# A change to a kernel

A Trainium2 kernel in raw Bass. Each change is traced through the code before it is run; then its result is given, and at the end why.

## The inputs

From the reference program:

~~~python
kernel_name = 'mk_xattn_ffn_d1_seqx_r8_6a6c9f'
~~~

The reference program's inputs, by name, type and shape:

~~~text
x: float32 [16, 256, 128]
ctx_1024: float32 [16, 1601, 128]
mask_BxS2_ik0: int32 [16, 1601]
L0_xattn_Wq: float32 [128, 128]
L0_xattn_bq: float32 [128]
L0_xattn_Wk: float32 [128, 128]
L0_xattn_bk: float32 [128]
L0_xattn_Wv: float32 [128, 128]
L0_xattn_bv: float32 [128]
L0_ffn_norm_scale: float32 [128]
L0_ffn_w_router: float32 [8, 128]
L0_ffn_w_up: float32 [8, 512, 128]
L0_ffn_w_down: float32 [8, 128, 256]
~~~

## The kernel

This version passes the check below. Parts that the changes do not touch are left out, as marked.

~~~python
from contextlib import ExitStack
import concourse.bass as bass
from concourse import mybir
F32 = mybir.dt.float32
F32R = mybir.dt.float32r
I32 = mybir.dt.int32
U32 = mybir.dt.uint32
ALU = mybir.AluOpType
ACT = mybir.ActivationFunctionType
AX = mybir.AxisListType
P = 128
LN_EPS = 1e-5
# ... lines 13 to 16 left out
BANK = 512
def wait(eng, sem, value):
    if not isinstance(value, int) or value > 0:
        eng.wait_ge(sem, value)
def xattn_moe(nc, x, ctx_rows, ctx_cols, mask, wq_t, wk_t, wv, bq, bk, bv, norm_scale, w_router_t,
              w_up_t, w_down_t, out):
    B, SQ, D = x.shape
    SK = ctx_rows.shape[1]
    E, _, H2 = w_up_t.shape
    H = H2 // 2
    QT = SQ // P
    UNITS = B * QT
# ... lines 29 to 37 left out
    SCALE = float(D) ** -0.5
    assert D == P and QT == 2 and B % 2 == 0 and B >= 6 and GROUPS == 4 and CW <= BANK and TAIL < P and HC == 2 and E == 8
    PAIRS = B // 2
    RING = 4
    TOP_K = 2
    FIRST_UNITS = UNITS * 3 // 4
    PHASES = 2
    NB = TOP_K * UNITS + E - 1
    FULL = TOP_K * FIRST_UNITS - E + 1
    COVERED = FULL + 2 * (E - 1) + 1
    SEGMENTS = 3 * E
    REGION = (UNITS + 1) * P
    ROWS = E * REGION + (E - 1) * P
    W = D + 2
    KEPT = 8
    FILLS = 2 * E - 1
    XR = 12
# ... lines 55 to 68 stand in the diff
    out_tiles = out.rearrange("b (p t) d -> p b t d", t=QT)
    rows_in = nc.dram_tensor("rows_in", [ROWS, W], F32, kind="Internal").ap()
    parts = nc.dram_tensor("parts", [TOP_K * TOK + FILLS * P, D], F32, kind="Internal").ap()
    part_tiles = parts[0:TOP_K * TOK].rearrange("(p u c) d -> p u c d", p=P, c=TOP_K)
    mbias_dram = nc.dram_tensor("mbias_dram", [B, SK], F32, kind="Internal").ap()
    st = ExitStack()
    with st:
        def sb(name, shape, dt=F32):
            return st.enter_context(nc.sbuf_tensor(name, shape, dt))
        def sem(name):
            return st.enter_context(nc.semaphore(name))
        wqt_sb = sb("wqt_sb", [P, D])
        wqk_sb = sb("wqk_sb", [P, D])
        side_sb = sb("side_sb", [P, 1])
        wqbk_rows = sb("wqbk_rows", [P, D + 1])
        xn1_wqbk = sb("xn1_wqbk", [P, QT, D + 1])
# ... lines 85 to 101 left out
        x_in = sb("x_in", [P, 2, QT, D])
        xn1 = sb("xn1", [P, 2, QT, D + 1])
# ... lines 104 to 111 left out
        qbk = sb("qbk", [P, 2, QT])
        st1 = sb("st1", [P, QT, 6])
        mv1 = sb("mv1", [P, QT, 2])
        ve1 = sb("ve1", [P, QT])
        rstd1 = sb("rstd1", [P, QT])
        attention = sb("attention", [P, max(SKE + 2 * SK + KT * P, ROOM * TOP_K * D)])
# ... lines 118 to 146 left out
        hot = sb("hot", [P, TOP_K, UNITS, E])
        both = sb("both", [P, UNITS, E], F32R)
        seen = sb("seen", [P, UNITS + 1, E], F32R)
        kept = sb("kept", [P, KEPT, TOP_K, W])
        base_all = sb("base_all", [P, UNITS, D])
        place = sb("place", [P, TOP_K, UNITS], I32)
        spot_k = sb("spot_k", [P, TOP_K, 2, E])
        place_f = sb("place_f", [P, TOP_K, 2])
        ones = sb("ones", [P, P])
        before = sb("before", [P, P])
# ... lines 157 to 160 left out
        limit_i = sb("limit_i", [P, E, UNITS], I32)
        limit = sb("limit", [P, E, UNITS])
        regions_i = sb("regions_i", [P, SEGMENTS + 1], I32)
        regions = sb("regions", [P, SEGMENTS + 1])
        count_i = sb("count_i", [P, NB], I32)
        count_f = sb("count_f", [P, NB])
        filled = sb("filled", [P, E, UNITS])
        reached = sb("reached", [P, 3, E])
        segments = sb("segments", [P, SEGMENTS])
        starts = sb("starts", [P, SEGMENTS + 1])
        begins = sb("begins", [P, SEGMENTS + 1])
        offsets = sb("offsets", [P, SEGMENTS + 1])
        jump = sb("jump", [P, SEGMENTS])
        past = sb("past", [P, max(FULL * E, (NB - FULL) * SEGMENTS)])
        turns = sb("turns", [P, FULL])
        owner_f = sb("owner_f", [P, FULL])
        start_f = sb("start_f", [P, FULL])
        ends_f = sb("ends_f", [P, PHASES, E])
        row_end = sb("row_end", [P, E], I32)
# ... lines 180 to 187 stand in the diff
        got = attention[:, 0:ROOM * TOP_K * D].rearrange("p (u c d) -> p u c d", u=ROOM, c=TOP_K)
        ps = st.enter_context(nc.psum_tensor("ps", [P, 8, BANK], F32))
        ps_scores = ps[:, 0:SCORE_CHUNKS, 0:CW]
        ps_turn = ps[:, 4:6, :]
        ps_o = ps[:, 6, :]
        ps_misc = ps[:, 7, :]
        RANK = 384
        s_consts_qk = sem("query_key_consts_loaded")
        s_consts = sem("other_consts_loaded")
        s_wdn = sem("down_weights_loaded")
        s_wup = sem("up_weights_loaded")
        s_wup_high = sem("up_weights_high")
        s_wup_low = sem("up_weights_low")
        s_mbias = [sem(f"mbias_loaded{j}") for j in range(2)]
# ... lines 202 to 209 left out
        s_stored = sem("stored")
# ... lines 211 to 214 left out
        s_got = [sem(f"parts_loaded{n}") for n in range(UNITS // CH)]
# ... lines 216 to 236 left out
        s_up = sem("up_ready")
# ... lines 238 to 246 left out
        s_xt_high = sem("block_turned_high")
# ... lines 248 to 274 left out
        s_xn2 = sem("xn2_ready")
        s_lg = sem("logits_read")
        s_top = sem("top_ready")
        s_sd = sem("sdiff_ready")
        s_topf = sem("top_f_ready")
        s_den = sem("den_ready")
        s_w1 = sem("gate1_ready")
        s_gates = sem("gates_ready")
        s_sg = sem("sg_ready")
        s_h = sem("h_ready")
        s_y2 = sem("block_result_ready")
        s_plan = sem("dispatch_step")
        s_place = sem("places_ready")
        s_hot = sem("choices_marked")
        s_spot = sem("spots_marked")
        s_summed = sem("spots_summed")
        s_owner = sem("owners_ready")
        s_part = sem("choices_summed")
        s_final = sem("result_ready")
        block = st.enter_context(nc.Block())
        def is_unit(u):
            return not isinstance(u, int) or 0 <= u < UNITS
        def is_block(m):
            return not isinstance(m, int) or 0 <= m < NB
        def run(eng, slot, before_steps, step):
            for u in range(UNITS - 1):
                slot(u // 4, u % 4)
            before_steps()
            for m in range(NB + 3):
                step(m)
# ... lines 305 to 310 stand in the diff
        @block.sync
        def _(sp):
            def load(i, j):
                b = 2 * i + j
                wait(sp, s_xn1, b - 1)
                wait(sp, s_xb, b - 1)
                sp.dma_start(x_in[:, j], x_tiles[b]).then_inc(s_x[j], 16)
                wait(sp, s_ctxt_low, b)
                sp.dma_start(ctxt_in[:], ctx_cols[b]).then_inc(s_ctxt, 16)
                if isinstance(i, int) and b == 0:
                    sp.wait_ge(s_mstore, 16)
                wait(sp, s_max, QT * (b - 1))
                sp.dma_start(mbias[:, j, 0:SK], mbias_dram[b].partition_broadcast(P)).then_inc(s_mbias[j], 16)
                wait(sp, s_pv, QT * (b - 1))
# ... lines 325 to 327 left out
            def load_expert(e):
                wait(sp, s_wup_low, e)
                sp.dma_start(wup_in[:].unsqueeze(1), w_up_t[bass.ds(e, 1)].rearrange("e d h -> d e h")).then_inc(s_wup, 16)
# ... lines 331 to 335 left out
            load(0, 0)
            for dst, src in ((wv_sb[:], wv), (wr_in[:], w_router_t), (bv_rows[:], bv.partition_broadcast(P)),
                             (norm_col[:], norm_scale)):
                sp.dma_start(dst, src).then_inc(s_consts, 16)
            load(0, 1)
            load_expert(0)
            for b in range(2, B):
                load(b // 2, b % 2)
                if b % 2 == 1:
                    load_expert(b // 2)
            end_regs = [sp.alloc_register(f"row_end{e}") for e in range(E)]
            start_regs = [sp.alloc_register(f"start_row{k}") for k in range(CH)]
            def fill_rest():
                sp.wait_ge(s_filler, 2)
                sp.dma_start(rows_in[E * REGION:ROWS].rearrange("(n p) w -> p n w", p=P), filler[:, E:FILLS]).then_inc(s_fill, 16)
            def fill_end(e):
                if e == 0:
                    sp.wait_ge(s_owner, 2)
                    sp.load(end_regs, row_end[0:1])
                row = sp.snap(end_regs[e], min_val=0, max_val=E * REGION - P)
                sp.dma_start(rows_in[bass.ds(row, P)], filler[:, e]).then_inc(s_fill, 16)
            def scattered(units):
                for r in range(KEPT):
                    sp.wait_ge(s_scat[r], 16 * TOP_K * len(range(r, units, KEPT)))
            def load_block(m):
                k = m % CH
                if m == 0:
                    sp.wait_ge(s_owner, 1)
                    scattered(FIRST_UNITS)
                if m == FULL:
                    sp.wait_ge(s_fill, 16 * (E + 1))
                    scattered(UNITS)
                if k == 0 or m == FULL:
                    n = min(CH - k, (FULL if m < FULL else NB) - m)
                    sp.load(start_regs[k:k + n], start_row[0:1, m:m + n])
                sent(sp, m - XR)
                row = sp.snap(start_regs[k], min_val=0, max_val=ROWS - P)
                sp.dma_start(blk_x[:, m % XR], rows_in[bass.ds(row, P)]).then_inc(s_blk[m % XR], 16)
            def load_parts(u, n):
                done = COVERED if u < FIRST_UNITS else NB
                if u in (0, FIRST_UNITS):
                    for m in range(done - XR, done):
                        sent(sp, m)
                if u == 0:
                    sp.wait_ge(s_exp, UNITS)
# ... lines 381 to 405 stand in the diff
        def _(pool):
            def make_xb(i, j):
                b = 2 * i + j
                pool.wait_ge(s_x[j], 16 * (i + 1))
                wait(pool, s_base, QT * (b - 1))
                wait(pool, s_xn2, QT * (b - 1))
                for t in range(QT):
                    last = pool.tensor_tensor(x1[:, 2 * j + t], x_in[:, j, t], bv_rows[:], ALU.add)
                last.then_inc(s_xb, 1)
            def rstd_of_x(i, j):
                pool.wait_ge(s_ve1, 2 * i + j + 1)
                wait(pool, s_xn1, 2 * i + j)
                pool.tensor_tensor(rstd1[:], ve1[:], minus_half[:], ALU.pow).then_inc(s_rs1, 1)
            def slot_first(i, k):
# ... lines 420 to 426 left out
            def slot_second(i, k):
                u = 4 * i + k
                if is_unit(u - 1):
# ... lines 430 to 436 left out
                    pool.tensor_tensor(shift2[:, j], rstd2[:, j], minus_mean[:].broadcast_to([P, 2]), ALU.mult)
                    pool.tensor_tensor(scale2[:, j], rstd2[:, j, 0:1], ones[:, 0:1], ALU.add).then_inc(s_coef, 1)
            def count_batch(b):
                at = 2 * b
                us = slice(2 * b, 2 * b + 2)
                pool.wait_ge(s_hot, 2 * b + 2)
                pool.tensor_tensor(both[:, us], hot[:, 0, us], hot[:, 1, us], ALU.add).then_inc(s_both, 1)
                pool.wait_ge(s_both, b + 1)
                for n in range(2):
                    wait(pool, s_seen, 2 * b + n)
                    pool.tensor_tensor(seen[:, at + n + 1], seen[:, at + n].bitcast(F32), both[:, 2 * b + n].bitcast(F32),
                                       ALU.add).then_inc(s_seen, 1)
            def name_results(b):
                r = 2 * b % KEPT
                pool.wait_ge(s_xn2, 2 * b + 2)
                pool.iota(kept[:, r:r + 2, :, D].bitcast(I32), pattern=[[TOP_K, 2], [1, TOP_K]], base=2 * b * TOP_K,
                          channel_multiplier=TOP_K * UNITS).then_inc(s_ids, 1)
# ... lines 454 to 480 left out
            pool.memset(ones[:], 1.0).then_inc(s_tables, 1)
            pool.iota(count_i[:], pattern=[[1, NB]], base=0, channel_multiplier=0).then_inc(s_tables, 1)
            pool.iota(region_i[:], pattern=[[REGION // P, E]], base=0, channel_multiplier=0).then_inc(s_tables, 1)
            pool.iota(limit_i[:], pattern=[[REGION, E], [P, UNITS]], base=0, channel_multiplier=0).then_inc(s_tables, 1)
            pool.iota(regions_i[:, 0:SEGMENTS], pattern=[[0, 3], [REGION, E]], base=0,
                      channel_multiplier=0).then_inc(s_tables, 1)
            pool.iota(regions_i[:, SEGMENTS:SEGMENTS + 1], pattern=[[0, 1]], base=E * REGION,
                      channel_multiplier=0).then_inc(s_tables, 1)
            pool.memset(starts[:], 0.0).then_inc(s_tables, 1)
            pool.memset(begins[:], 0.0).then_inc(s_tables, 1)
# ... lines 491 to 494 left out
            pool.affine_select(out=before[:], in_=ones[:], compare_op=ALU.is_gt, fill=0.0, base=0,
                               pattern=[[1, P]], channel_multiplier=-1).then_inc(s_tables, 1)
            pool.tensor_copy(count_f[:], count_i[:]).then_inc(s_tables, 1)
            pool.tensor_copy(ones_r[:], ones[:]).then_inc(s_tables, 1)
            pool.tensor_copy(seen[:, 0], region_i[:]).then_inc(s_tables, 1)
            pool.tensor_copy(limit[:], limit_i[:]).then_inc(s_tables, 1)
            pool.tensor_copy(regions[:], regions_i[:]).then_inc(s_tables, 1)
# ... lines 502 to 505 left out
            def slot(u):
# ... lines 507 to 522 left out
            for u in range(UNITS - 1):
                slot(u)
            for u, m in enumerate(LATE_SLOTS):
                if m < 3:
                    slot(UNITS - 1 + u)
            for m in range(NB):
                if m + 3 in LATE_SLOTS:
                    slot(UNITS - 1 + LATE_SLOTS.index(m + 3))
                if m + 2 == LATE_SLOTS[3]:
                    name_results(B - 1)
                    for n in range(2):
                        scatter(TOP_K * (UNITS - 3) + n)
                if m == LAST_RANK:
                    for n in range(2 * TOP_K):
                        scatter(TOP_K * (UNITS - 2) + n)
                send_result(m)
        @block.scalar
        def _(act):
# ... lines 541 to 545 left out
            def prep_xt(i, j):
# ... lines 547 to 549 left out
                act.activation(xt_sb[:], ps_misc[:, 0:SQ], ACT.Copy).then_inc(s_xtc, 1)
            def norm_unit(u):
# ... lines 552 to 554 left out
                act.activation(kept[:, u % KEPT, :, 0:D], x1[:, u % RING:u % RING + 1].broadcast_to([P, TOP_K, D]),
                               ACT.Identity, bias=shift2[:, u % 2, 1:2], scale=rstd2[:, u % 2, 1:2]).then_inc(s_xn2, 1)
            def add_skip(u):
                act.activation(base_all[:, u], x1[:, u % RING], ACT.Identity, bias=shift2[:, u % 2, 0:1],
# ... lines 559 to 566 left out
            def slot(i, k):
# ... lines 568 to 574 left out
                if is_unit(u - 2):
                    act.wait_ge(s_rt, u - 1)
                    wait(act, s_logits, u - 3)
                    act.activation(xnt[:, k % 2], ps_misc[:, 0:P], ACT.Copy).then_inc(s_rtc, 1)
                    add_skip(u - 2)
                wait(act, s_pv, min(u, UNITS) if isinstance(u, int) else u)
                for g in range(GROUPS - 1):
                    if is_unit(u):
                        act.wait_ge(s_turned, GROUPS * u + g + 1)
                        act.activation(probs_t[:, g * BANK:(g + 1) * BANK], ps_turn[:, g % 2],
                                       ACT.Copy).then_inc(s_pt_act, 1)
# ... lines 586 to 589 left out
                if is_unit(u):
                    act.wait_ge(s_pv, u + 1)
                    wait(act, s_attn, u - 1)
                    act.activation(o_t[:, k % 2], ps_o[:, 0:P], ACT.Copy).then_inc(s_ot, 1)
# ... lines 594 to 599 left out
            def split_ctxt(i, j):
                b = 2 * i + j
                act.wait_ge(s_ctxt, 16 * (b + 1))
                wait(act, s_scores, QT * (b - 1))
                act.activation(ctxt_high[:, j, 0:SK], ctxt_in[:], ACT.Copy).then_inc(s_ctxt_high, 1)
            def split_up_weights(e):
                act.wait_ge(s_wup, 16 * (e + 1))
                if e == 0:
                    act.wait_ge(s_consts, N_CONSTS)
                act.activation(wup_high[:, bass.ds(e, 1)], wup_in[:].unsqueeze(1), ACT.Copy,
                               scale=norm_col[:]).then_inc(s_wup_high, 1)
            prep_xt(0, 0)
            split_ctxt(0, 0)
            exp_unit(0, 0)
# ... lines 614 to 628 stand in the diff
                    act.activation(hid_t[:, m % 2], ps[:, 4 + m % 2, 0:HC * P], ACT.Copy).then_inc(s_htc, 1)
                if is_block(m - 3):
                    n = m - 3
                    act.wait_ge(s_down, n + 1)
# ... lines 633 to 639 stand in the diff
                dve.memset(spare[:, n:n + 1], 0.0)
            def ln1_stats(i, j):
                dve.wait_ge(s_x[j], 16 * (i + 1))
                for t in range(QT):
                    last = dve.bn_stats(st1[:, t], x_in[:, j, t])
                last.then_inc(s_st1, 1)
            def ln1_moments(i, j):
                dve.wait_ge(s_st1, 2 * i + j + 1)
                take_waits(0)
                for t in range(QT):
                    last = dve.bn_aggr(mv1[:, t], st1[:, t])
                last.then_inc(s_mv1, 1)
            def ln1_var(i, j):
                dve.wait_ge(s_mv1, 2 * i + j + 1)
                dve.tensor_scalar(ve1[:], mv1[:, :, 1], LN_EPS, None, ALU.add).then_inc(s_ve1, 1)
            def ln1_norm(i, j):
# ... lines 656 to 658 left out
                for t in range(QT):
                    last = dve.tensor_scalar(xn1[:, j, t, 0:D], x_in[:, j, t], mv1[:, t, 0:1], rstd1[:, t:t + 1],
                                             ALU.subtract, ALU.mult)
                last.then_inc(s_xn1, 1)
            def prep_gt(i, j):
                b = 2 * i + j
                dve.wait_ge(s_gt, b + 1)
                wait(dve, s_scores, QT * (b - 1))
                dve.tensor_scalar(gt_high[:, j], ps_misc[:, 0:SQ], side_sb[:, 0:1], None, ALU.add).then_inc(s_gth, 1)
                dve.wait_ge(s_gth, b + 1)
                dve.scalar_tensor_tensor(gt_low[:, j], ps_misc[:, 0:SQ], side_sb[:, 0:1], gt_high[:, j].bitcast(F32),
                                         ALU.add, ALU.subtract).then_inc(s_gtc, 1)
            def query_bias(i, j):
                b = 2 * i + j
                dve.wait_ge(s_xn1, b + 1)
                wait(dve, s_ebias, QT * (b - 1))
                take_waits(5)
                for t in range(QT):
                    last = dve.tensor_tensor_reduce(out=xn1_wqbk[:, t], in0=xn1[:, j, t], in1=wqbk_rows[:], scale=1.0, scalar=0.0,
                                                    op0=ALU.mult, op1=ALU.add, accum_out=qbk[:, j, t:t + 1])
                last.then_inc(s_qbk, 1)
            def maximum(i, k):
# ... lines 681 to 686 left out
                dve.tensor_tensor_reduce(out=scores.rearrange("p (c w) -> p c w", c=SCORE_CHUNKS), in0=ps_scores,
                                         in1=mbias[:, j].rearrange("p (c w) -> p c w", c=SCORE_CHUNKS), scale=1.0,
                                         scalar=LOWEST, op0=ALU.add, op1=ALU.max,
                                         accum_out=smax[:, k:k + 1]).then_inc(s_max, 1)
            def bias_sum(i, k):
# ... lines 692 to 695 left out
                dve.tensor_scalar(smax2[:, k:k + 1], smax[:, k:k + 1], qbk[:, j, k % 2:k % 2 + 1], -SCALE, ALU.add,
                                  ALU.mult).then_inc(s_max2, 1)
            def bias(i, k):
                u = 4 * i + k
                dve.wait_ge(s_max2, u + 1)
                dve.scalar_tensor_tensor(ebias[:, k:k + 1], qbk[:, k // 2, k % 2:k % 2 + 1], SCALE, smax2[:, k:k + 1],
                                         ALU.mult, ALU.add).then_inc(s_ebias, 1)
# ... lines 703 to 707 left out
            def post(i, kk):
# ... lines 709 to 713 left out
                dve.scalar_tensor_tensor(x1[:, r], ps_o[:, 0:D], rsum[:, r:r + 1], x1[:, r], ALU.mult,
                                         ALU.add).then_inc(s_x1, 1)
# ... lines 716 to 724 left out
            def ln2_var(i, kk):
# ... lines 726 to 729 left out
                dve.scalar_tensor_tensor(ve2[:], ve_mul[:], mv2[:, 1:2], ve_add[:], ALU.mult, ALU.add).then_inc(s_ve2, 1)
                wait(dve, s_coef, u)
                dve.tensor_scalar(minus_mean[:], mv2[:, 0:1], -1.0, None, ALU.mult).then_inc(s_mm, 1)
# ... lines 733 to 740 left out
            def best_difference(i, kk):
                wait(dve, s_e2, 4 * i + kk)
                dve.tensor_tensor(sdiff[:], top[:, 1:2], top[:, 0:1], ALU.subtract).then_inc(s_sd, 1)
# ... lines 744 to 748 left out
            def gates_sum(i, kk):
                dve.wait_ge(s_e2, 4 * i + kk + 1)
                dve.tensor_scalar(den[:], e2[:, kk % 2], 1.0, None, ALU.add).then_inc(s_den, 1)
            def gates_hot(i, kk):
                u = 4 * i + kk
                dve.wait_ge(s_topf, u + 1)
                dve.tensor_tensor(hot[:, :, u], iota_f[:].unsqueeze(1).broadcast_to([P, TOP_K, E]),
                                  top_f[:, kk % 2].unsqueeze(2).broadcast_to([P, TOP_K, E]), ALU.is_equal).then_inc(s_hot, 1)
# ... lines 757 to 760 left out
            def gates_second(i, kk):
                dve.wait_ge(s_w1, 4 * i + kk + 1)
                w = unit_gates(i, kk)
                dve.tensor_tensor(w[:, 1:2], w[:, 0:1], e2[:, kk % 2], ALU.mult).then_inc(s_gates, 1)
            def split_ctxt(i, j):
                b = 2 * i + j
                dve.wait_ge(s_ctxt_high, b + 1)
                wait(dve, s_scores, QT * (b - 1))
                dve.tensor_tensor(ctxt_low[:, j, 0:SK], ctxt_in[:], ctxt_high[:, j, 0:SK].bitcast(F32),
                                  ALU.subtract).then_inc(s_ctxt_low, 1)
            def split_up_weights(e):
                dve.wait_ge(s_wup_high, e + 1)
                dve.scalar_tensor_tensor(wup_low[:, bass.ds(e, 1)], wup_in[:].unsqueeze(1), norm_col[:],
                                         wup_high[:, bass.ds(e, 1)].bitcast(F32), ALU.mult, ALU.subtract).then_inc(s_wup_low, 1)
# ... lines 775 to 780 left out
            def slot(i, k):
# ... lines 782 to 789 left out
                if k == (3 if i < PAIRS - 1 else 2) and is_unit(u):
# ... lines 791 to 832 left out
                if prep and is_unit(u - 3):
                    gates_second(i, k - 3)
                if is_unit(u - 2):
                    best_number(i, k - 2)
                if ln1:
                    ln1_norm(*ahead)
                if prep:
                    prep_gt(*nxt)
                if is_unit(u) and prep:
                    last_probs_t(i, k)
                if prep:
                    query_bias(*nxt)
                if u % 2 == 1 and u >= 5:
                    find_places((u - 5) // 2)
# ... lines 847 to 853 stand in the diff
            def ln1(i, j):
                ln1_stats(i, j)
                ln1_moments(i, j)
                ln1_var(i, j)
                ln1_norm(i, j)
            dve.wait_ge(s_wqk, 1)
            dve.tensor_copy(wqk_sb[:], ps_misc[:, 0:D])
            dve.tensor_copy(wqbk_rows[:], ps_misc[:, D:2 * D + 1])
            dve.tensor_copy(side_sb[:], ps_misc[:, 2 * D + 1:2 * D + 2]).then_inc(s_wqkc, 1)
            ln1(0, 0)
            dve.wait_ge(s_pad, 3)
            prep_gt(0, 0)
            dve.wait_ge(s_ones1, 1)
            query_bias(0, 0)
# ... lines 868 to 873 left out
            dve.tensor_scalar(wr_sb[:], wr_in[:], norm_col[:], None, ALU.mult).then_inc(s_wr, 1)
            planned = [0]
            def then(instruction):
                planned[0] += 1
                instruction.then_inc(s_plan, 1)
                dve.wait_ge(s_plan, planned[0])
            def find_places(b):
                us = slice(2 * b, 2 * b + 2)
                dve.wait_ge(s_rank, b + 1)
                if 2 * b + 2 in (FIRST_UNITS, UNITS):
                    g = 0 if 2 * b + 2 == FIRST_UNITS else 1
                    then(dve.tensor_copy(ends_f[:, g], ps_misc[:, RANK + 2 * E:RANK + 3 * E]))
                spots = ps_misc[:, RANK:RANK + 2 * E].rearrange("p (u e) -> p u e", u=2)
                dve.tensor_tensor(spot_k[:], hot[:, :, us], spots.unsqueeze(1).broadcast_to([P, TOP_K, 2, E]),
                                  ALU.mult).then_inc(s_spot, 1)
                dve.wait_ge(s_spot, b + 1)
                dve.tensor_reduce(place_f[:], spot_k[:], AX.X, ALU.add).then_inc(s_summed, 1)
                dve.wait_ge(s_summed, b + 1)
                dve.tensor_copy(place[:, :, us], place_f[:]).then_inc(s_place, 1)
            def reach(n, ends, units, first, compare):
                shape = [P, E, units]
                then(dve.tensor_tensor(filled[:, :, 0:units], ends.unsqueeze(2).broadcast_to(shape),
                                       limit[:, :, first:first + units], compare))
                return dve.tensor_reduce(reached[:, n], filled[:, :, 0:units], AX.X, ALU.add)
            def order_segments(n):
                then(dve.tensor_tensor_scan(begins[:, 1:n + 1], ones[:, 0:n], segments[:, 0:n], 0.0, ALU.mult, ALU.add))
                then(dve.tensor_tensor(offsets[:, 0:n + 1], starts[:, 0:n + 1], begins[:, 0:n + 1], ALU.subtract))
                then(dve.scalar_tensor_tensor(offsets[:, 0:n + 1], offsets[:, 0:n + 1], float(P), regions[:, 0:n + 1], ALU.mult,
                                              ALU.add))
                then(dve.tensor_tensor(jump[:, 0:n], offsets[:, 1:n + 1], offsets[:, 0:n], ALU.subtract))
            def table_full():
                dve.wait_ge(s_tables, 15)
                then(reach(0, ends_f[:, 0], FIRST_UNITS, 1, ALU.is_ge))
                then(reach(1, ends_f[:, 0], FIRST_UNITS, 0, ALU.is_gt))
                dve.tensor_copy(starts[:, E:SEGMENTS].rearrange("p (a e) -> p a e", e=E), reached[:, 0:2])
# ... lines 909 to 944 stand in the diff
                    dve.wait_ge(s_base, UNITS)
                us = slice(CH * n % ROOM, CH * n % ROOM + CH)
                dve.wait_ge(s_got[n], 16)
                dve.tensor_tensor(got[:, us, 0], got[:, us, 0], got[:, us, 1], ALU.add).then_inc(s_part, 1)
            def add_base(n):
                us = slice(CH * n % ROOM, CH * n % ROOM + CH)
                dve.wait_ge(s_part, n + 1)
# ... lines 952 to 959 stand in the diff
                                             ALU.mult).then_inc(s_sg, 1)
                    dve.wait_ge(s_sg, m + 1)
# ... lines 962 to 979 stand in the diff
        def _(pe):
            pe.wait_ge(s_consts_qk, N_CONSTS)
            pe.wait_ge(s_pad, 3)
            pe.wait_ge(s_ident, 1)
            def prep_xt(i, j, routed):
                b = 2 * i + j
                pe.wait_ge(s_xn1, b + 1)
                wait(pe, s_lg, routed)
                wait(pe, s_gtc, b)
                for t in range(QT):
                    last = pe.transpose(ps_misc[:, t * P:(t + 1) * P], xn1[:, j, t, 0:D], ident[:])
                last.then_inc(s_xt, 1)
            def prep_gt(i, j):
                b = 2 * i + j
                pe.wait_ge(s_xtc, b + 1)
                pe.matmul(ps_misc[:, 0:SQ], wqk_sb[:], xt_sb[:], start=True, stop=True).then_inc(s_gt, 1)
            def score(i, k):
# ... lines 997 to 1001 left out
                for c in range(SCORE_CHUNKS):
                    products = ((gt_high, ctxt_high), (gt_high, ctxt_low), (gt_low, ctxt_high))
                    for m, (queries, keys) in enumerate(products):
                        last = pe.matmul(ps_scores[:, c], queries[:, j, (k % 2) * P:(k % 2 + 1) * P],
                                         keys[:, j, c * CW:(c + 1) * CW], start=m == 0, stop=m == len(products) - 1)
                last.then_inc(s_scores, 1)
            def turn(i, k, g):
# ... lines 1009 to 1015 left out
                for t in range(4 * g, min(4 * g + 4, KT)):
                    n = batch_part(t)
                    last = pe.transpose(ps_turn[0:n, g % 2, (t - 4 * g) * P:(t - 4 * g + 1) * P],
                                        probs[:, k % 2, t * P:t * P + n], ident[:])
                last.then_inc(s_turned, 1)
            def times_ctx(i, k, g):
# ... lines 1022 to 1030 left out
                for t in range(4 * g, min(4 * g + 4, KT)):
                    n = batch_part(t)
                    last = pe.matmul(ps_o[:, 0:P], ctx_sb[0:n, j, t], probs_t[0:n, t * P:(t + 1) * P],
                                     start=t == 0, stop=t == KT - 1)
                if g == GROUPS - 1:
                    last.then_inc(s_pv, 1)
# ... lines 1037 to 1039 left out
            def slot(i, k):
# ... lines 1041 to 1077 left out
            pe.matmul(ps_misc[:, D:2 * D], bk_col[:].broadcast_to([P, P]), wqt_sb[:], start=True, stop=True)
            pe.matmul(ps_misc[:, 2 * D:2 * D + 1], bq_col[:].broadcast_to([P, P]), bk_col[:], start=True, stop=True)
# ... lines 1080 to 1086 left out
            def rank_batch(b):
# ... lines 1088 to 1091 left out
                pe.wait_ge(s_lg, min(2 * b + 4, UNITS))
                spots = ps_misc[:, RANK:RANK + 2 * E]
                pe.matmul(spots, before_r[:], both[:, 2 * b:2 * b + 2].rearrange("p u e -> p (u e)"), start=True, stop=False)
                last = pe.matmul(spots, ones_r[:], seen[:, at:at + 2].rearrange("p u e -> p (u e)"), start=False, stop=True)
                if 2 * b + 2 in (FIRST_UNITS, UNITS):
                    last = pe.matmul(ps_misc[:, RANK + 2 * E:RANK + 3 * E], ones_r[:], seen[:, at + 2], start=True, stop=True)
                last.then_inc(s_rank, 1)
            def turn_block(m):
                pe.wait_ge(s_blk[m % XR], 16 * (m // XR + 1))
                wait(pe, s_xt_low, m)
                pe.transpose(ps[:, 0, 0:P], blk_x[:, m % XR, 0:D], ident[:]).then_inc(s_bxt, 1)
            owner_regs = [pe.alloc_register(f"owner{k}") for k in range(2 * CH)]
            def load_owners(m):
                n = min(CH, NB - m)
                k = m % (2 * CH)
                pe.load(owner_regs[k:k + n], owner[0:1, m:m + n])
            def expert(m):
                return pe.snap(owner_regs[m % (2 * CH)], min_val=0, max_val=E - 1)
# ... lines 1110 to 1129 stand in the diff
                        pe.wait_ge(s_pt_dve, UNITS)
                        pe.wait_ge(s_pt_act, 3 * UNITS)
                    wait(pe, s_htc, m - 3)
                    for c in range(HC):
                        last = pe.transpose(ps[:, 4 + m % 2, c * P:(c + 1) * P], hid[:, m % 2, c * P:(c + 1) * P], ident[:])
                    last.then_inc(s_ht, 1)
                if is_block(m - 3):
                    e = expert(m - 3)
                    pe.wait_ge(s_htc, m - 2)
                    if m == 3:
                        pe.wait_ge(s_x1, UNITS)
                    wait(pe, s_y2, m - 4)
                    for c in range(HC):
                        last = pe.matmul(ps[:, (1, 6)[m % 2], 0:D], hid_t[:, (m - 3) % 2, c * P:(c + 1) * P],
                                         wdn_sb[:, bass.ds(e, 1), c].rearrange("p a d -> p (a d)"),
                                         start=c == 0, stop=c == HC - 1)
                    last.then_inc(s_down, 1)
                if m == LAST_RANK:
                    rank_batch(B - 1)
            def before_steps():
                pe.wait_ge(s_wdn, 16 * E)
                pe.wait_ge(s_wup_low, E)
# ... lines 1152 to 1158 stand in the diff
    import numpy as np
    import concourse.bacc as bacc
    from concourse.bass_utils import run_bass_kernel_spmd
    def turned(a, *axes):
        return np.ascontiguousarray(np.asarray(a).transpose(*axes))
    arrays = {
        "x": np.ascontiguousarray(x),
        "ctx_rows": np.ascontiguousarray(ctx_1024),
        "ctx_cols": turned(ctx_1024, 0, 2, 1),
        "mask": np.ascontiguousarray(mask_BxS2_ik0),
        "wq_t": turned(L0_xattn_Wq, 1, 0),
        "wk_t": turned(L0_xattn_Wk, 1, 0),
        "wv": np.ascontiguousarray(L0_xattn_Wv),
        "bq": np.asarray(L0_xattn_bq).reshape(-1, 1),
# ... lines 1173 to 1185 left out
~~~

## The check

Each version is built for the chip and then run in the instruction-level simulator with its race detector on. The run must end, and the outputs must be finite and agree with the reference within bounds. A version can fail by a data race, a semaphore race, a deadlock, NaN or inf, wrong values, a read of memory that it has not written, or a refusal by the build. The simulator fills memory that was never written with NaN and refuses most reads of bytes that still belong to an earlier tile.

## Change 1, to the kernel above

~~~diff
--- before.py
+++ after.py
@@ -55,14 +55,14 @@
     YR = 6
     ROOM = 24
     CH = 4
-    LATE_SLOTS = [0, 2, 5, 8]
-    LAST_RANK = 11
+    LATE_SLOTS = [0, 2, 6, 9]
+    LAST_RANK = 12
+    TABLE_STEP = LAST_RANK + 3
+    AHEAD = 2
     FILL_LOAD = FULL - E - 4
-    PART_LOAD = COVERED + 8
     SUM_STEP = COVERED + 10
     SUMMED_EARLY = 2
-    STORED_EARLY = SUMMED_EARLY // 2
-    assert E == PAIRS and FIRST_UNITS % 4 == 0 and FIRST_UNITS <= ROOM and PART_LOAD + FIRST_UNITS // CH <= NB
+    assert E == PAIRS and FIRST_UNITS % 4 == 0 and FIRST_UNITS <= ROOM
     def batch_part(t):
         return P if t < KT - 1 else TAIL
     x_tiles = x.rearrange("b (p t) d -> b p t d", t=QT)
@@ -180,8 +180,8 @@
         owner = sb("owner", [P, NB], I32)
         start_row = sb("start_row", [P, NB], I32)
         blk_x = sb("blk_x", [P, XR, W])
-        xt_high = sb("xt_high", [P, 2, P], F32R)
-        xt_low = sb("xt_low", [P, 2, P], F32R)
+        xt_high = sb("xt_high", [P, AHEAD + 1, P], F32R)
+        xt_low = sb("xt_low", [P, AHEAD + 1, P], F32R)
         inner = mbias[:].rearrange("p a n -> p (a n)")[:, YR * D:YR * D + 4 * 2 * H].rearrange("p (s j h) -> p s j h", s=4, j=2)
         th, sg, hid, hid_t = inner[:, 0], inner[:, 1], inner[:, 2], inner[:, 3]
         blk_y = mbias[:].rearrange("p a n -> p (a n)")[:, 0:YR * D].rearrange("p (j d) -> p j d", j=YR)
@@ -305,6 +305,11 @@
                 if m in LATE_SLOTS:
                     u = UNITS - 1 + LATE_SLOTS.index(m)
                     slot(u // 4, u % 4)
+        def store(eng, n):
+            eng.wait_ge(s_final, n + 1)
+            us = slice(CH * n, CH * n + CH)
+            eng.dma_start(out_tiles[:, CH * n // QT:CH * (n + 1) // QT],
+                          base_all[:, us].rearrange("p (b t) d -> p b t d", t=QT)).then_inc(s_stored, 16)
         def sent(eng, m):
             if m >= 0:
                 eng.wait_ge(s_sent[m % XR], 16 * (m // XR + 1))
@@ -381,25 +386,15 @@
                     sp.wait_ge(s_pv, UNITS)
                 wait(sp, s_final, -(-(u + n - ROOM) // CH))
                 sp.dma_start(got[:, u % ROOM:u % ROOM + n], part_tiles[:, u:u + n]).then_inc(s_got[u // CH], 16)
-            def store(n):
-                sp.wait_ge(s_final, n + 1)
-                us = slice(CH * n, CH * n + CH)
-                sp.dma_start(out_tiles[:, CH * n // QT:CH * (n + 1) // QT],
-                             base_all[:, us].rearrange("p (b t) d -> p b t d", t=QT)).then_inc(s_stored, 16)
             fill_rest()
             for m in range(NB):
                 load_block(m)
                 if FILL_LOAD <= m < FILL_LOAD + E:
                     fill_end(m - FILL_LOAD)
-                n = m - PART_LOAD
-                if 0 <= n < FIRST_UNITS // CH:
-                    load_parts(CH * n, CH)
-            for n in range(STORED_EARLY):
-                store(n)
-            for u in range(FIRST_UNITS, UNITS, CH):
+            for u in range(0, UNITS, CH):
                 load_parts(u, CH)
-            for n in range(STORED_EARLY, UNITS // CH):
-                store(n)
+            for n in range(FIRST_UNITS // CH, UNITS // CH):
+                store(sp, n)
             sp.wait_ge(s_stored, 16 * UNITS // CH)
         N_CONSTS = 4 * 16
         @block.gpsimd
@@ -614,15 +609,18 @@
             split_ctxt(0, 1)
             def block_xt(m):
                 act.wait_ge(s_bxt, m + 1)
-                wait(act, s_up, m - 1)
-                act.activation(xt_high[:, m % 2], ps[:, 0, 0:P], ACT.Copy).then_inc(s_xt_high, 1)
+                wait(act, s_up, m - AHEAD)
+                act.activation(xt_high[:, m % (AHEAD + 1)], ps[:, 0, 0:P], ACT.Copy).then_inc(s_xt_high, 1)
+            def before_steps():
+                for m in range(AHEAD):
+                    block_xt(m)
             def step(m):
-                if is_block(m + 1):
-                    block_xt(m + 1)
                 if is_block(m):
                     act.wait_ge(s_up, m + 1)
                     wait(act, s_sg, m - 1)
                     act.activation(th[:, m % 2], ps[:, 2 + m % 2, H:H2], ACT.Tanh, scale=0.5).then_inc(s_th, 1)
+                if is_block(m + AHEAD):
+                    block_xt(m + AHEAD)
                 if is_block(m - 2):
                     act.wait_ge(s_ht, m - 1)
                     wait(act, s_down, m - 3)
@@ -633,7 +631,9 @@
                     sent(act, n - YR)
                     act.activation(blk_y[:, n % YR], ps[:, (1, 6)[m % 2], 0:D], ACT.Copy,
                                    scale=blk_x[:, n % XR, D + 1:D + 2]).then_inc(s_y2, 1)
-            run(act, slot, lambda: block_xt(0), step)
+            run(act, slot, before_steps, step)
+            for n in range(FIRST_UNITS // CH):
+                store(act, n)
         @block.vector
         def _(dve):
             def take_waits(n):
@@ -847,7 +847,7 @@
                 if u == FIRST_UNITS + 4:
                     table_full()
                 if u == FIRST_UNITS + 5:
-                    table_rows(0, FULL, E)
+                    table_rows()
             dve.wait_ge(s_mask, 16)
             dve.tensor_scalar(mbias_rows, mask_i, 0, MASKED, ALU.is_equal, ALU.mult).then_inc(s_mrows, 1)
             dve.wait_ge(s_iota, 1)
@@ -909,36 +909,54 @@
                 dve.tensor_tensor(segments[:, E:2 * E], reached[:, 1], reached[:, 0], ALU.subtract)
                 then(dve.tensor_copy(segments[:, 0:E], reached[:, 0]))
                 order_segments(E)
-            def table_all():
-                dve.tensor_copy(row_end[:], ends_f[:, 1])
-                then(reach(2, ends_f[:, 1], UNITS, 0, ALU.is_gt))
-                then(dve.tensor_tensor(segments[:, 2 * E:SEGMENTS], reached[:, 2], reached[:, 1], ALU.subtract))
-                order_segments(SEGMENTS)
-            def table_owners(first, end, n):
-                js = end - first
-                passed = past[:, 0:js * n].rearrange("p (j s) -> p j s", s=n)
-                then(dve.tensor_tensor(passed, begins[:, 1:n + 1].unsqueeze(1).broadcast_to([P, js, n]),
-                                       count_f[:, first:end].unsqueeze(2).broadcast_to([P, js, n]), ALU.is_le))
-                then(dve.tensor_reduce(owner_f[:, 0:js], passed, AX.X, ALU.add))
-                if n > E:
+            def table_rows():
+                passed = past[:, 0:FULL * E].rearrange("p (j s) -> p j s", s=E)
+                then(dve.tensor_tensor(passed, begins[:, 1:E + 1].unsqueeze(1).broadcast_to([P, FULL, E]),
+                                       count_f[:, 0:FULL].unsqueeze(2).broadcast_to([P, FULL, E]), ALU.is_le))
+                then(dve.tensor_reduce(owner_f[:], passed, AX.X, ALU.add))
+                dve.tensor_scalar(owner[:, 0:FULL], owner_f[:], E - 1.0, None, ALU.min)
+                then(dve.tensor_tensor(passed, passed, jump[:, 0:E].unsqueeze(1).broadcast_to([P, FULL, E]), ALU.mult))
+                then(dve.tensor_reduce(start_f[:], passed, AX.X, ALU.add))
+                dve.scalar_tensor_tensor(start_row[:, 0:FULL], count_f[:, 0:FULL], float(P), start_f[:], ALU.mult,
+                                         ALU.add).then_inc(s_owner, 1)
+            def table_rest(n):
+                js = NB - FULL
+                passed = past[:, 0:js * SEGMENTS].rearrange("p (j s) -> p j s", s=SEGMENTS)
+                if n == 0:
+                    dve.tensor_copy(row_end[:], ends_f[:, 1])
+                    then(dve.tensor_tensor(filled[:], ends_f[:, 1].unsqueeze(2).broadcast_to([P, E, UNITS]), limit[:], ALU.is_gt))
+                if n == 1:
+                    then(dve.tensor_reduce(reached[:, 2], filled[:], AX.X, ALU.add))
+                if n == 2:
+                    then(dve.tensor_tensor(segments[:, 2 * E:SEGMENTS], reached[:, 2], reached[:, 1], ALU.subtract))
+                    then(dve.tensor_tensor_scan(begins[:, 1:SEGMENTS + 1], ones[:, 0:SEGMENTS], segments[:], 0.0, ALU.mult, ALU.add))
+                if n == 3:
+                    then(dve.tensor_tensor(offsets[:], starts[:], begins[:], ALU.subtract))
+                    then(dve.scalar_tensor_tensor(offsets[:], offsets[:], float(P), regions[:], ALU.mult, ALU.add))
+                if n == 4:
+                    then(dve.tensor_tensor(jump[:], offsets[:, 1:SEGMENTS + 1], offsets[:, 0:SEGMENTS], ALU.subtract))
+                if n == 5:
+                    then(dve.tensor_tensor(passed, begins[:, 1:SEGMENTS + 1].unsqueeze(1).broadcast_to([P, js, SEGMENTS]),
+                                           count_f[:, FULL:NB].unsqueeze(2).broadcast_to([P, js, SEGMENTS]), ALU.is_le))
+                if n == 7:
+                    then(dve.tensor_reduce(owner_f[:, 0:js], passed, AX.X, ALU.add))
+                if n == 8:
                     then(dve.tensor_tensor(turns[:, 0:js], passed[:, :, E - 1], passed[:, :, 2 * E - 1], ALU.add))
                     then(dve.scalar_tensor_tensor(owner_f[:, 0:js], turns[:, 0:js], -float(E), owner_f[:, 0:js], ALU.mult,
                                                   ALU.add))
-                dve.tensor_scalar(owner[:, first:end], owner_f[:, 0:js], E - 1.0, None, ALU.min)
-            def table_starts(first, end, n):
-                js = end - first
-                passed = past[:, 0:js * n].rearrange("p (j s) -> p j s", s=n)
-                then(dve.tensor_tensor(passed, passed, jump[:, 0:n].unsqueeze(1).broadcast_to([P, js, n]), ALU.mult))
-                then(dve.tensor_reduce(start_f[:, 0:js], passed, AX.X, ALU.add))
-                dve.scalar_tensor_tensor(start_row[:, first:end], count_f[:, first:end], float(P), start_f[:, 0:js], ALU.mult,
-                                         ALU.add).then_inc(s_owner, 1)
-            def table_rows(first, end, n):
-                table_owners(first, end, n)
-                table_starts(first, end, n)
+                if n == 9:
+                    dve.tensor_scalar(owner[:, FULL:NB], owner_f[:, 0:js], E - 1.0, None, ALU.min)
+                if n == 10:
+                    then(dve.tensor_tensor(passed, passed, jump[:].unsqueeze(1).broadcast_to([P, js, SEGMENTS]), ALU.mult))
+                if n == 12:
+                    then(dve.tensor_reduce(start_f[:, 0:js], passed, AX.X, ALU.add))
+                if n == 13:
+                    dve.scalar_tensor_tensor(start_row[:, FULL:NB], count_f[:, FULL:NB], float(P), start_f[:, 0:js], ALU.mult,
+                                             ALU.add).then_inc(s_owner, 1)
             def split_block(m):
                 dve.wait_ge(s_xt_high, m + 1)
-                wait(dve, s_up, m - 1)
-                dve.tensor_tensor(xt_low[:, m % 2], ps[:, 0, 0:P], xt_high[:, m % 2].bitcast(F32),
+                wait(dve, s_up, m - AHEAD)
+                dve.tensor_tensor(xt_low[:, m % (AHEAD + 1)], ps[:, 0, 0:P], xt_high[:, m % (AHEAD + 1)].bitcast(F32),
                                   ALU.subtract).then_inc(s_xt_low, 1)
             def sum_choices(n):
                 if n == 0:
@@ -952,8 +970,6 @@
                 dve.tensor_tensor(base_all[:, CH * n:CH * n + CH], base_all[:, CH * n:CH * n + CH], got[:, us, 0],
                                   ALU.add).then_inc(s_final, 1)
             def step(m):
-                if is_block(m + 1):
-                    split_block(m + 1)
                 if is_block(m):
                     dve.wait_ge(s_th, m + 1)
                     dve.scalar_tensor_tensor(sg[:, m % 2], th[:, m % 2], 1.0, ps[:, 2 + m % 2, H:H2], ALU.add,
@@ -962,18 +978,18 @@
                     wait(dve, s_ht, m - 1)
                     dve.scalar_tensor_tensor(hid[:, m % 2], sg[:, m % 2], 0.5, ps[:, 2 + m % 2, 0:H], ALU.mult,
                                              ALU.mult).then_inc(s_h, 1)
+                if is_block(m + AHEAD):
+                    split_block(m + AHEAD)
                 if m == LAST_RANK + 1:
                     find_places(B - 1)
-                if m == LAST_RANK + 3:
-                    table_all()
-                if m == LAST_RANK + 5:
-                    table_owners(FULL, NB, SEGMENTS)
-                if m == LAST_RANK + 6:
-                    table_starts(FULL, NB, SEGMENTS)
+                table_rest(m - TABLE_STEP)
                 n = m - SUM_STEP
                 if 0 <= n < 2 * SUMMED_EARLY and n % 2 == 0:
                     (sum_choices, add_base)[n // 2 % 2](n // 4)
-            run(dve, slot, lambda: split_block(0), step)
+            def before_steps():
+                for m in range(AHEAD):
+                    split_block(m)
+            run(dve, slot, before_steps, step)
             for n in range(SUMMED_EARLY, 2 * (UNITS // CH)):
                 (sum_choices, add_base)[n % 2](n // 2)
         @block.tensor
@@ -1110,20 +1126,20 @@
             def step(m):
                 if m == FULL - CH - 1:
                     pe.wait_ge(s_owner, PHASES)
-                if is_block(m + 1):
-                    turn_block(m + 1)
                 if is_block(m):
                     e = expert(m)
                     pe.wait_ge(s_xt_low, m + 1)
                     wait(pe, s_h, m - 1)
                     products = ((xt_high, wup_high), (xt_high, wup_low), (xt_low, wup_high))
                     for n, (rows, weights) in enumerate(products):
-                        last = pe.matmul(ps[:, 2 + m % 2], rows[:, m % 2],
+                        last = pe.matmul(ps[:, 2 + m % 2], rows[:, m % (AHEAD + 1)],
                                          weights[:, bass.ds(e, 1)].rearrange("p a h -> p (a h)"), start=n == 0,
                                          stop=n == len(products) - 1)
                     last.then_inc(s_up, 1)
                     if m % CH == CH - 1 and is_block(m + 1):
                         load_owners(m + 1)
+                if is_block(m + AHEAD):
+                    turn_block(m + AHEAD)
                 if is_block(m - 2):
                     pe.wait_ge(s_h, m - 1)
                     if m == 2:
@@ -1152,7 +1168,8 @@
                 pe.wait_ge(s_max, UNITS)
                 pe.wait_ge(s_owner, 1)
                 load_owners(0)
-                turn_block(0)
+                for m in range(AHEAD):
+                    turn_block(m)
             run(pe, slot, before_steps, step)
 def kernel(x, ctx_1024, mask_BxS2_ik0, L0_xattn_Wq, L0_xattn_bq, L0_xattn_Wk, L0_xattn_bk, L0_xattn_Wv,
            L0_xattn_bv, L0_ffn_norm_scale, L0_ffn_w_router, L0_ffn_w_up, L0_ffn_w_down):
~~~

### Trace

1. The hunks, in order.
 - Constants: `LATE_SLOTS` becomes [0, 2, 6, 9] and `LAST_RANK` becomes 12. New are `TABLE_STEP = LAST_RANK + 3` and `AHEAD = 2`. `PART_LOAD` and `STORED_EARLY` go.
 - Buffers: `xt_high` and `xt_low` go from 2 slots to `AHEAD + 1` = 3.
 - A shared `store(eng, n)` on `s_final` and `s_stored` replaces the sync-only one.
 - Sync: `load_parts` moves after the block loop, and sync stores only n = 6 and 7.
 - Scalar: `before_steps` copies blocks 0 and 1, `block_xt(m + AHEAD)` follows the tanh, and stores n = 0 to 5 come at the end.
 - Vector: `table_rows()` has fixed bounds. `table_rest(n)` spreads the second table over steps; it touches `filled`, `reached`, `begins`, `offsets`, `jump`, `past`, `owner`, `start_row` and `s_owner`. `split_block(m + AHEAD)` follows the hidden product.
 - Tensor: `turn_block(m + AHEAD)` follows the up product; bank 0, `xt_*` slot m % 3.

2. Sizes. The asserts give E = 8 and E == PAIRS, so B = 16, UNITS = 32 and FIRST_UNITS = 24. NB = 64 + 7 = 71, FULL = 48 - 8 + 1 = 41, COVERED = 56, SEGMENTS = 24. FILL_LOAD = 41 - 8 - 4 = 29 and SUM_STEP = 66. TABLE_STEP = 15.

3. Slots of `xt_high` and `xt_low`. Is a slot rewritten while the tensor engine reads it? Block m uses slot m % 3, last held by block m - 3. `wait(act, s_up, m - AHEAD)` for m = 3 asks `s_up` >= 1, which is the completion of block 0's last product. `split_block` has the same wait. For m = 30 it asks 28, so block 27 is done. Closed. The growth is 2 × 128 × 4 = 1024 bytes per partition, which is small.

4. PSUM bank 0. `turn_block(1)` in `before_steps` waits `s_xt_low` >= 1, which the vector engine posts after reading block 0 from bank 0. The scalar read of block 0 precedes that through `s_xt_high` >= 1. The start then runs: turn 0, scalar copy 0, vector split 0, turn 1, copy 1, split 1. No cycle there, and no two engines on the bank at once.

5. Steady order in one step. Tensor: up(m), then turn(m+2), then the hid transpose and down product. Scalar: tanh(m), then block_xt(m+2). Vector: sg and hid(m), then split(m+2). At m = 0, up(0) needs `s_xt_low` >= 1, met in the prologue. turn(2) needs `s_xt_low` >= 2, also from the prologue. block_xt(2) needs no `s_up` since m - AHEAD = 0. Tensor step 1 needs `s_xt_low` >= 2 and `s_h` through `wait(pe, s_h, m - 1)`, which at m = 1 is 0. No cycle among the three engines, provided each block is loaded.

6. `table_rest` data flow. n = 0 writes `filled`, n = 1 reduces it to `reached[:, 2]`, n = 2 makes `segments` and `begins`, n = 3 `offsets`, n = 4 `jump`, n = 5 `passed`. n = 7 and 8 make `owner_f`, n = 9 writes `owner`, n = 10 and 12 build `start_f`, and n = 13 writes `start_row`. Each product used later is waited for through `then`, including `passed` before it is overwritten at n = 10. `turns` and `owner_f` are [P, 41] against js = 30, and `past` is max(328, 720) = 720 columns. The Trainium skill warns that same-engine read-after-write needs a semaphore, and `then` supplies it. Arithmetic closes.

7. When does `s_owner` reach 2? The first increment is in `table_rows`; the second is only in `if n == 13:`. With `table_rest(m - TABLE_STEP)` that is vector step m = 15 + 13 = 28. Before the change it was in step LAST_RANK + 6 = 17.

8. Who waits for that second increment? The tensor engine at m == FULL - CH - 1 = 36, which is later than 28. Also sync, in `fill_end(0)`: `sp.wait_ge(s_owner, 2)`. The sync loop calls `load_block(m)` and then, for `FILL_LOAD <= m < FILL_LOAD + E`, `fill_end(m - FILL_LOAD)`. At m = 29 it issues block 29 and then halts at `s_owner` >= 2. Block 30 is issued only after this wait passes.

9. Does the vector engine reach `table_rest(13)` without block 30? In step 28 the order is `sg`, `hid`, then `if is_block(m + AHEAD): split_block(m + AHEAD)`, then `table_rest(m - TABLE_STEP)`. `split_block(30)` runs first, with `dve.wait_ge(s_xt_high, 31)`. The 31st increment is scalar's `block_xt(30)` in its step 28, which waits `s_bxt` >= 31. That is tensor's `turn_block(30)` in its step 28, with `pe.wait_ge(s_blk[m % XR], 16 * (m // XR + 1))`, here `s_blk[6]` >= 48.

10. Can `s_blk[6]` be 48 by then? The printed loads on that semaphore are blocks 6, 18 and 30, 16 each. Blocks 6 and 18 give 32. Only `load_block(30)` gives the last 16, and sync is at `fill_end(0)` of m = 29. The ring is closed:
 - sync waits for `s_owner` = 2 from vector step 28;
 - vector waits for `s_xt_high` = 31 from scalar;
 - scalar waits for `s_bxt` = 31 from tensor;
 - tensor waits for `s_blk[6]` = 48 from sync.
 No data value or timing enters it. With the old lookahead of one block and the table at step 17, `split_block(18)` needed only block 18, far below 29.

11. Could an earlier increment or a skipped wait open the ring? `wait_ge` in `fill_end` is unconditional at e == 0. Vector calls `table_rest` once per step, so n = 13 cannot come before m = 28. `table_rows` posts a single increment. Sync's waits up to 29 are satisfiable: `sent(sp, 17)` concerns a block finished by about step 20. Nothing printed stops the engines before this point.

12. Remaining places. In `load_parts(0)` after the loop, sync first issues block 70, which needs block 58 sent, and then waits for blocks 44 to 55. Vector waits for `s_got[0]` at step 66, by which time block 58 can be through the pipeline. Closed. Later parts wait for `s_final` >= 1 at u = 24, which vector posts after part 0. Stores from two queues add 8 × 16 = 128 to `s_stored`, and the only printed wait asks for the full 128, so the mixing leaves no intermediate count in use.

13. Weighing. The slot ring, bank 0, the table arithmetic and the stores hold. The second table's end moved to step 28, behind a split of block 30, while sync refuses to load block 30 until that table exists. The cycle occurs on every schedule, before any output is stored. The forecast is a hang with sync at `fill_end(0)`, tensor at `turn_block(30)`, scalar at `block_xt(30)` and vector at `split_block(30)`.

Verdict before the run: it deadlocks (chance of passing: 3 in 100).

### Result

The version deadlocked.

~~~text
DeadlockException: Deadlock detected!
simulate(): machine quiescent with 6 timeline(s) still parked — deadlock:
  Core 0: PE waits for SP, SP waits for DVE, DVE waits for PE.
  Core 0: PE is stuck at I-9641 (EventSemaphore, just before kernel.py:1118): block_rows_loaded6 (Sem125) is 32 and must be >= 48. SP I-499 (DMACopy, kernel.py:378) would add 16, but comes 4 instructions after I-484, where SP is stuck; 3 more instructions would add to it.
  Core 0: SP is stuck at I-484 (TensorLoad, kernel.py:359): owners_ready (Sem235) is 1 and must be >= 2. DVE I-6090 (TensorScalarPtr, kernel.py:954) would add 1, but comes 3 instructions after I-6086, where DVE is stuck.
  Core 0: DVE is stuck at I-6086 (TensorScalarPtr, kernel.py:979): hidden_turned (Sem182) is 26 and must be >= 27. PE I-9646 (Matmult, kernel.py:1150) would add 1, but comes 4 instructions after I-9641, where PE is stuck; 44 more instructions would add to it.
  Core 0: ACT is stuck at I-3196 (EventSemaphore, just before kernel.py:613): block_turned (Sem180) is 30 and must be >= 31. PE I-9642 (Matmult, kernel.py:1118) would add 1, but comes 1 instruction after I-9641, where PE is stuck; 40 more instructions would add to it.
  Core 0: PL is stuck at I-1829 (RegisterMove, just before kernel.py:516): block_result_ready (Sem229) is 25 and must be >= 26. ACT I-3203 (Activation, kernel.py:632) would add 1, but comes 5 instructions after I-3196, where ACT is stuck; 45 more instructions would add to it.
~~~

## Trying a fix

Steps 8 to 10 found it: SP holds at `owners_ready` 1 of 2, PE at `block_rows_loaded6` 32 of 48. DVE stops at `hidden_turned` 26 of 27, just before the forecast split. Block 30 must be issued before `fill_end(0)`; moving `FILL_LOAD` by one supplies that and keeps the spread table.

~~~diff
--- before.py
+++ after.py
@@ -60,5 +60,5 @@
     TABLE_STEP = LAST_RANK + 3
     AHEAD = 2
-    FILL_LOAD = FULL - E - 4
+    FILL_LOAD = FULL - E - 3
     SUM_STEP = COVERED + 10
     SUMMED_EARLY = 2
~~~

`FILL_LOAD` becomes 30, so sync issues block 30 before waiting for `s_owner` 2. Vector step 28 needs no block beyond 30, so `table_rest(13)` can finish and release sync. The fills run at loads 30 to 37, still before load 41 counts all nine. The margin is exactly one block. The main risk is a later fault hidden by the hang, in the moved part loads or the stores from two queues; their printed waits appear to hold. Chance of passing: 88 in 100.

The patched version passed the check.

The pass confirms that sync can reach `s_owner` = 2 once block 30 is issued; the patched version was not run on a chip. The patch cures the fault and gives up starting the end fills one load earlier. "Block 30 must be issued before `fill_end(0)`" is too strong: `TABLE_STEP` one lower, untested, would need only block 29. "The margin is exactly one block" is false: step 28 needs block 30, the last one issued, so none is spare.

## Why change 1 failed

The deciding rule comes from the code: a wait can be met only if its increment can be reached without anything that the waiting queue issues after that wait. The Trainium skill's page on debugging hangs names unsatisfiable semaphore waits as a cause of hangs, so a chip would hang too (not run). Before the change the table ended at vector step 17, with a lookahead of one block, so it needed only block 18.

The trace in hindsight. Steps 7 and 8 decided the case together with the ring of step 10. Step 10, "The printed loads on that semaphore are blocks 6, 18 and 30": blocks 42, 54 and 66 add to it as well. Sync issues them after block 30, so they do not open the ring, and 32 of 48 is the right count at the hang. Vector's place is wrong. Step 9 gives the order rightly but passes over the `s_ht` wait before `hid`. Step 10, "vector waits for `s_xt_high` = 31 from scalar", and step 13, "vector at `split_block(30)`": vector stops earlier in step 28, at the `s_ht` wait. Step 11, "Nothing printed stops the engines before this point": that wait does. Step 6, "Each product used later is waited for through `then`": the `row_end` and `owner` writes have no `then`. The deadlocked run never reaches what step 12 describes; the patched version keeps those lines and passed.

To carry over. When a change delays a semaphore's increment by pipeline steps or deepens the lookahead, check that the engine that posts the increment, and each engine that it depends on, can get there using only the blocks that the waiting load queue issues before its wait.
